# A change to a kernel

A Trainium2 kernel in raw Bass. Each change is traced through the code before it is run; then its result is given, and at the end why.

## The inputs

The reference program's inputs, by name, type and shape:

~~~text
x: float32 [32, 64, 128]
ctx_1024: float32 [32, 1601, 128]
mask_BxS2_bf1: bool [32, 1601]
L0_xattn_self_out_w: float32 [128, 128]
L0_xattn_self_out_b: float32 [128]
L0_xattn_cross_in_w: float32 [384, 128]
L0_xattn_cross_in_b: float32 [384]
L0_xattn_cross_out_w: float32 [128, 128]
L0_xattn_cross_out_b: float32 [128]
L0_xattn_ln1_g: float32 [128]
L0_xattn_ln1_b: float32 [128]
L0_xattn_ln2_g: float32 [128]
L0_xattn_ln2_b: float32 [128]
L0_xattn_ln3_g: float32 [128]
L0_xattn_ln3_b: float32 [128]
L0_xattn_ffn_w1: float32 [512, 128]
L0_xattn_ffn_b1: float32 [512]
L0_xattn_ffn_w2: float32 [128, 512]
L0_xattn_ffn_b2: float32 [128]
L0_attn_Wq: float32 [128, 128]
L0_attn_Wk: float32 [128, 128]
L0_attn_Wv: float32 [128, 128]
L0_attn_Wo: float32 [128, 128]
L0_attn_fmq_w: float32 [16, 16]
L0_attn_fmq_b: float32 [16]
L0_attn_fmk_w: float32 [16, 16]
L0_attn_fmk_b: float32 [16]
L0_attn_rms_w: float32 [16]
L0_ffn_Wr: float32 [128, 8]
L0_ffn_br: float32 [8]
L0_ffn_W1: float32 [8, 128, 192]
L0_ffn_b1: float32 [8, 192]
L0_ffn_W2: float32 [8, 192, 128]
L0_ffn_b2: float32 [8, 128]
L1_xattn_Wq: float32 [1024, 128]
L1_xattn_Wkv: float32 [2048, 128]
L1_xattn_Wout: float32 [128, 1024]
L1_xattn_b_out: float32 [128]
L1_attn_wq: float32 [128, 128]
L1_attn_bq: float32 [128]
L1_attn_wk: float32 [128, 128]
L1_attn_bk: float32 [128]
L1_attn_wv: float32 [128, 128]
L1_attn_bv: float32 [128]
L1_attn_wg: float32 [128, 128]
L1_attn_bg: float32 [128]
L1_attn_wo: float32 [128, 128]
L1_attn_bo: float32 [128]
L1_attn_wd: float32 [16, 128]
L1_attn_bd: float32 [16]
L1_attn_gamma: float32 [128]
L1_attn_beta: float32 [128]
L1_ffn_Wr: float32 [128, 8]
L1_ffn_br: float32 [8]
L1_ffn_W1: float32 [8, 128, 512]
L1_ffn_b1: float32 [8, 512]
L1_ffn_W2: float32 [8, 128, 512]
L1_ffn_b2: float32 [8, 512]
L1_ffn_W3: float32 [8, 512, 128]
L1_ffn_b3: float32 [8, 128]
~~~

## The kernel

This version passes the check below. Parts that the changes do not touch are left out, as marked.

~~~python
from contextlib import ExitStack
import numpy as np
import concourse.bass as bass
from concourse import mybir
P = 128
B, L, D = 32, 64, 128
S = 1601
PAIRS = B // 2
G = 4
GROUPS = PAIRS // G
H = 16
HD = D // H
HP = H // 2
LH = 8
LD = D // LH
XD = 64
HR = 32
HV = HD + 1
STEPS = 7
E = 8
F0 = 512
F1 = 192
F2 = 512
U1 = E * F1 // P
FT = F2 // P
TOPU = 5
PAD = 8 - TOPU
EPS = 1e-5
BIG = 3.0e38
GONE = -1.0e30
# ... lines 31 to 38 left out
AX = mybir.AxisListType.X
STAGES = 9
def layout(items):
    at, n = {}, 0
    for name, w in items:
        at[name] = (n, w)
        n += w
# ... lines 46 to 52 stand in the diff
R_ITEMS = [("self_out_b", D), ("c_out_b", D), ("ln1_g", D), ("ln1_b", D), ("ln2_g", D), ("ln2_b", D),
           ("ln3_g", D), ("ln3_b", D), ("ffn_b2", D), ("rms", D), ("x_b", D), ("a_bv", D), ("a_bg", D),
           ("a_bo", D), ("a_g", D), ("a_b", D), ("br1", E), ("br2", E), ("a_bd", H)]
R_AT, R_N = layout(R_ITEMS)
C_ITEMS = [("ident", P), ("head8", H), ("head16", LH), ("stack", L), ("half", 2), ("avg64", P), ("avg512", P),
# ... lines 58 to 61 left out
def constants():
# ... lines 63 to 72 left out
    row = p % L
# ... lines 74 to 77 left out
    row = p % HR
# ... lines 79 to 105 left out
def build(nc, A, out, stages=STAGES):
    ctx = ExitStack()
    with ctx:
        c = Shared()
        c.nc, c.A, c.out = nc, A, out
        c.sem = lambda name: ctx.enter_context(nc.semaphore(name))
        sb = lambda name, shape, dt=F32: ctx.enter_context(nc.sbuf_tensor(name, shape, dt))
        c.ps = ctx.enter_context(nc.psum_tensor("banks", [P, 8, 512], F32))
        c.w = sb("weights", [P, W_N])
        c.r = sb("rows", [P, R_N])
        c.c = sb("consts", [P, C_N])
        c.x = sb("x", [P, PAIRS, D])
        c.y = sb("y", [P, PAIRS, D])
        c.xT = sb("xT", [P, PAIRS + 1, D])
        c.o = sb("o", [P, PAIRS, D])
        c.fold = sb("fold", [P, H, D])
        c.foldv = sb("foldv", [P, H, D])
        c.one = sb("one", [P, 1])
        c.dec = sb("minus_5_ln2", [P, 1])
# ... lines 125 to 130 stand in the diff
            s, n = W_AT[name]
            return c.w[:, s + a:s + (n if b is None else b)]
        def R(name):
            s, n = R_AT[name]
            return c.r[:, s:s + n]
        def C(name):
            s, n = C_AT[name]
            return c.c[:, s:s + n]
        c.W, c.R, c.C = W, R, C
        c.loaded = ctx.enter_context(nc.semaphore("inputs_loaded"))
        c.stored = ctx.enter_context(nc.semaphore("output_stored"))
# ... lines 142 to 144 left out
        for n, segment in enumerate(segments):
# ... lines 146 to 151 left out
            c.sem = new_sem
# ... lines 153 to 157 left out
def run_segment(c, parts, last):
    nc = c.nc
    before = []
    for m in parts:
        m.before, before = before, m.after
    with nc.Block() as block:
# ... lines 164 to 172 left out
        def _(sp):
# ... lines 174 to 180 left out
        def _(pe):
            run("pe", pe)
        @block.vector
        def _(dve):
            run("dve", dve)
        @block.scalar
        def _(act):
            run("act", act)
        @block.gpsimd
        def _(pool):
# ... lines 191 to 193 left out
        self.c, self.at = c, 0
    def f32(self, *shape):
        n = int(np.prod(shape))
        v = self.c.arena[:, self.at:self.at + n]
        self.at += n
        assert self.at <= self.c.ARENA, self.at
        if len(shape) > 1:
            names = "abcd"[:len(shape)]
            v = v.rearrange(f"p ({' '.join(names)}) -> p {' '.join(names)}", **dict(zip(names[1:], shape[1:])))
        return v
# ... lines 204 to 212 left out
def nth(g, j, per=G):
    return g * per + (j + 1)
def spread(ap, n, axis=2):
    if axis == 2:
        return ap.unsqueeze(2).to_broadcast([P, ap.shape[1], n])
    return ap.unsqueeze(1).to_broadcast([P, n, ap.shape[1]])
def setup(c):
    A = c.A
    m = Stage()
    constant = c.sem("constants_set")
    def sp(eng):
        eng.dma_start(c.w[:], A["weights"]).then_inc(c.loaded, 16)
        eng.dma_start(c.r[:], A["rows"]).then_inc(c.loaded, 16)
        eng.dma_start(c.c[:], A["consts"]).then_inc(c.loaded, 16)
        eng.dma_start(c.x[:], A["x"].rearrange("(i b) l d -> (b l) i d", b=2)).then_inc(c.loaded, 16)
    def pool(eng):
        eng.memset(c.xT[:, PAIRS, :], 0.0).then_inc(constant, 1)
# ... lines 230 to 237 stand in the diff
    dve.memset(c.spare[:, n:n + 1], 0.0)
    c.spared += 1
def wait_if(eng, sem, value):
    if value > 0:
        eng.wait_ge(sem, value)
class Norm:
    def __init__(self, c, k, name, affine=None):
        self.c, self.affine = c, affine
        self.stats = k.f32(G, 6)
        self.mv = k.f32(G, 2)
        self.rstd = k.f32(G, 1)
        self.s_stats, self.s_mv, self.s_rstd = (c.sem(f"{name}_{n}") for n in ("stats", "mean_var", "rstd"))
        self.log = k.f32(G)
        self.s_log = c.sem(f"{name}_log")
        self.ready = c.sem(f"{name}_ready")
        if affine:
            self.s_n, self.s_g = c.sem(f"{name}_normed"), c.sem(f"{name}_scaled")
    def dve(self, eng, g, src, dst, wait=None):
        for j in range(G):
            if wait:
                wait(j)
            eng.bn_stats(self.stats[:, j, :], src(j)).then_inc(self.s_stats, 1)
# ... lines 260 to 263 left out
        last = self.s_n if self.affine else self.ready
# ... lines 265 to 276 left out
    def act(self, eng, g):
        eng.wait_ge(self.s_mv, g * G + G)
        eng.activation(self.log, self.mv[:, :, 1], ACT.Ln, bias=self.c.eps[:, 0:1]).then_inc(self.s_log, 1)
        eng.wait_ge(self.s_log, g + 1)
        eng.activation(self.rstd[:, :, 0], self.log, ACT.Exp, scale=-0.5).then_inc(self.s_rstd, 1)
class Turn:
    def __init__(self, c, name):
        self.c = c
        self.ps, self.ready = c.sem(f"{name}_psum"), c.sem(f"{name}_ready")
    def pe(self, eng, g, src, bank, made):
        for j in range(G):
            eng.wait_ge(made, nth(g, j))
            eng.transpose(bank(j), src(j), self.c.C("ident")).then_inc(self.ps, 1)
    def act(self, eng, g, bank, dst, **kw):
        for j in range(G):
            eng.wait_ge(self.ps, nth(g, j))
            eng.activation(dst(j), bank(j), ACT.Identity if kw else ACT.Copy, **kw).then_inc(self.ready, 1)
# ... lines 294 to 296 left out
        self.spread = k.f32(G, 2, H * L)
# ... lines 298 to 366 left out
def self_attention(c):
    m = Stage()
    k = Carver(c)
    xn, xT = k.f32(G, D), k.f32(G, D)
    sc = k.f32(G, H, L + PAD)
    rest = k.f32(G, H, L + PAD)
    m8 = k.f32(G, H, 8)
    pr = k.f32(G, H * L)
    den, rden = k.f32(G, H), k.f32(G, H)
    on, oT, t = k.f32(G, D), k.f32(G, D), k.f32(G, D)
    pre, ln1 = Norm(c, k, "sa_pre"), Norm(c, k, "sa_ln1", ("ln1_g", "ln1_b"))
    turn, turno, turny = Turn(c, "sa_xT"), Turn(c, "sa_oT"), Turn(c, "sa_yT")
    mix = HeadMix(c, k, "sa")
    s = {n: c.sem(f"sa_{n}") for n in ("sentinels", "scores_copied", "top8", "marked", "shifted", "exps", "probs",
                                       "sums", "recips", "heads", "proj", "added", "biased", "y_kept")}
# ... lines 382 to 409 left out
                eng.tensor_reduce(den[:, j, :], heads(pr[:, j, :]), AX, ALU.add).then_inc(s["sums"], 1)
# ... lines 411 to 426 left out
    def pe(eng):
        for g in range(GROUPS):
            wait_if(eng, turny.ready, g * G)
            turn.pe(eng, g, rows(xn), A_, pre.ready)
            mix.pe_values(eng, g, rows(xT), turn.ready, c.C("ident"))
            mix.pe_scores(eng, g, rows(xT), turn.ready, None)
            mix.pe_turn(eng, g, rows(pr), s["probs"], s["scores_copied"])
            mix.pe_mix(eng, g)
            turno.pe(eng, g, rows(on), B_, s["heads"])
            for j in range(G):
                eng.wait_ge(turno.ready, nth(g, j))
                eng.matmul(A_(j), oT[:, j, :], c.W("self_out"), start=True, stop=True).then_inc(s["proj"], 1)
            turny.pe(eng, g, rows(on), B_, ln1.ready)
# ... lines 440 to 456 left out
    def pool(eng):
        for g in range(GROUPS):
            mix.pool_spread(eng, g, rows(xT), turn.ready)
            for j in range(G):
                eng.wait_ge(s["top8"], nth(g, j))
                eng.tensor_tensor(heads(pr[:, j, :]), sc[:, j, :, 0:L],
                                  m8[:, j, :, PAD:PAD + 1].to_broadcast([P, H, L]),
                                  ALU.subtract).then_inc(s["shifted"], 1)
            for j in range(G):
                eng.wait_ge(ln1.ready, nth(g, j))
                eng.tensor_copy(c.y[:, g * G + j, :], on[:, j, :]).then_inc(s["y_kept"], 1)
    m.engines = dict(pe=pe, dve=dve, act=act, pool=pool)
    m.after = [(turny.ready, PAIRS), (s["y_kept"], PAIRS)]
# ... lines 470 to 475 left out
    ctxT = k.f32(2, S)
# ... lines 477 to 480 left out
    pr = k.f32(4, 1024)
# ... lines 482 to 488 left out
    sem = lambda n: c.sem(f"x0_{n}")
# ... lines 490 to 769 left out
        eng.tensor_copy(unit, c.C("ident")).then_inc(unit_made, 1)
# ... lines 771 to 845 left out
    m.engines = dict(sp=sp, pool=pool, pe=pe, dve=dve, act=act)
    m.after = [(f_out, PAIRS * UNITS)]
    return m
def rows(buf):
    return lambda j: buf[:, j, :]
def feed_forward(c):
# ... lines 852 to 854 left out
    x2T, hT = k.f32(G * P), k.f32(F0 // P, G * P)
    ln2, ln3 = Norm(c, k, "ff_ln2", ("ln2_g", "ln2_b")), Norm(c, k, "ff_ln3", ("ln3_g", "ln3_b"))
    turn = Turn(c, "ff_xT")
# ... lines 858 to 878 left out
    def act(eng):
        for g in range(GROUPS):
            wait_if(eng, s["x_ready"], g * G)
            for j in range(G):
                eng.activation(oT[:, j, :], c.o[:, g * G + j, :], ACT.Identity,
                               bias=c.W("c_bv")).then_inc(s["o_copied"], 1)
            ln2.act(eng, g)
            turn.act(eng, g, B_, lambda j: x2T[:, j * P:(j + 1) * P])
            for f in range(F0 // P):
                eng.wait_ge(s["hidden_psum"], g * (F0 // P) + f + 1)
                eng.activation(hT[:, f, :], c.ps[:, f, :], ACT.Gelu, bias=c.W("ffn_b1", f, f + 1)).then_inc(s["hidden"], 1)
            ln3.act(eng, g)
# ... lines 891 to 909 left out
                eng.tensor_tensor(x, x, t[:, j, :], ALU.add).then_inc(s["x_ready"], 1)
    m.engines = dict(pe=pe, dve=dve, act=act)
    m.after = [(s["x_ready"], PAIRS)]
    return m
def linear_attention(c):
# ... lines 915 to 917 left out
    xn, xT = k.f32(G, D), k.f32(G, D)
    qf, kf, v = k.f32(G, 2, P), k.f32(G, 2, P), k.f32(G, D)
    qs = k.f32(G, 2, 2, LH * L)
    at = k.f32(G, LH * L)
    sq, on, oT = k.f32(G, D), k.f32(G, D), k.f32(G, D)
    ss, lg, rr = k.f32(G, LH), k.f32(G, LH), k.f32(G, LH)
    pre, turn, turno = Norm(c, k, "la_pre"), Turn(c, "la_xT"), Turn(c, "la_oT")
# ... lines 925 to 961 left out
    def act(eng):
# ... lines 963 to 968 left out
        for g in range(GROUPS):
            pre.act(eng, g)
            turn.act(eng, g, A_, rows(xT))
            for j in range(G):
                eng.wait_ge(s["proj"], nth(g, j))
                for dst, at_, b in ((qf, 0, "l_bq"), (kf, P, "l_bk")):
                    src = c.ps[:, 2 * j + 1, at_:at_ + P]
                    eng.activation(dst[:, j, 0, :], src, ACT.Exp, bias=c.W(b)).then_inc(s["features"], 1)
                    eng.activation(dst[:, j, 1, :], src, ACT.Exp, scale=-1.0,
                                   bias=nb[:, 0:1] if b == "l_bq" else nb[:, 1:2]).then_inc(s["features"], 1)
# ... lines 979 to 987 left out
    def pool(eng):
        for g in range(GROUPS):
            for j in range(G):
                for f in range(2):
                    eng.wait_ge(s["features"], g * 5 * G + 5 * j + 1 + f)
                    for b in range(2):
                        eng.tensor_tensor(qs[:, j, f, b, :].rearrange("p (h q) -> p h q", h=LH),
                                          spread(qf[:, j, f, b * L:(b + 1) * L], LH, 1), spread(c.C("head16"), L),
                                          ALU.mult).then_inc(s["spread"], 1)
    def dve(eng):
        for g in range(GROUPS):
            pre.dve(eng, g, lambda j: c.x[:, g * G + j, :], rows(xn))
            for j in range(G):
                eng.wait_ge(s["attn_psum"], nth(g, j))
                eng.tensor_tensor(at[:, j, :].rearrange("p (h q) -> p h q", h=LH),
                                  c.ps[:, 2 * j, :].rearrange("p (h q) -> p h q", h=LH),
                                  spread(c.C("causal"), LH, 1), ALU.mult).then_inc(s["attn"], 1)
            for j in range(G):
                eng.wait_ge(s["squares"], nth(g, j))
                eng.tensor_reduce(ss[:, j, :], heads(sq[:, j, :], LH), AX, ALU.add).then_inc(s["sums"], 1)
            eng.wait_ge(s["rstd"], g + 1)
            for j in range(G):
                eng.tensor_tensor(heads(on[:, j, :], LH), heads(B_(j), LH), spread(rr[:, j, :], LD),
                                  ALU.mult).then_inc(s["scaled"], 1)
            for j in range(G):
                eng.wait_ge(s["scaled"], nth(g, j))
                eng.tensor_tensor(on[:, j, :], on[:, j, :], c.R("rms"), ALU.mult).then_inc(s["heads"], 1)
            for j in range(G):
                eng.wait_ge(s["out_psum"], nth(g, j))
                x = c.x[:, g * G + j, :]
                eng.tensor_tensor(x, B_(j), x, ALU.add).then_inc(s["x_ready"], 1)
    m.engines = dict(pe=pe, dve=dve, act=act, pool=pool)
    m.after = [(s["x_ready"], PAIRS)]
    return m
def mixture(c, layer):
# ... lines 1023 to 1226 stand in the diff
def queries_1(c):
    m = Stage()
    k = Carver(c)
    w = k.f32(4, HP * D)
    xn = k.f32(G, D)
    pre, turn = Norm(c, k, "q1_pre"), Turn(c, "q1_xT")
    s = {n: c.sem(f"q1_{n}") for n in ("w_loaded", "fold_psum", "folded")}
    def sp(eng):
        eng.dma_start(w.rearrange("p a n -> p (a n)"), c.A["xw"]).then_inc(s["w_loaded"], 16)
    def pe(eng):
        eng.wait_ge(s["w_loaded"], 16)
        for a in range(2):
            if a == 1:
                eng.wait_ge(s["folded"], 4)
            for q in range(4):
                for h2 in range(2):
                    r = slice(h2 * XD, (h2 + 1) * XD)
                    for x in range(2):
                        hp = 2 * q + x
                        mm = eng.matmul(c.ps[:, 2 * q + h2, x * D:(x + 1) * D], w[r, 2 * a, hp * D:(hp + 1) * D],
                                        w[r, 2 * a + 1, hp * D:(hp + 1) * D], start=True, stop=True)
                mm.then_inc(s["fold_psum"], 1)
        eng.wait_ge(s["folded"], 8)
        for g in range(GROUPS):
            turn.pe(eng, g, rows(xn), lambda j: c.ps[:, 2 * j, 0:P], pre.ready)
    def act(eng):
        for a, dst in ((0, c.fold), (1, c.foldv)):
            for q in range(4):
                eng.wait_ge(s["fold_psum"], 4 * a + q + 1)
                eng.activation(dst[:, 4 * q:4 * q + 4, :].rearrange("p (x h) d -> p h x d", h=2),
                               c.ps[:, 2 * q:2 * q + 2, 0:2 * D].rearrange("p h (x d) -> p h x d", x=2),
                               ACT.Copy).then_inc(s["folded"], 1)
        for g in range(GROUPS):
            pre.act(eng, g)
            turn.act(eng, g, lambda j: c.ps[:, 2 * j, 0:P], lambda j: c.xT[:, g * G + j, :])
    def dve(eng):
        for g in range(GROUPS):
            pre.dve(eng, g, lambda j: c.x[:, g * G + j, :], rows(xn), wait=lambda j: wait_if(eng, turn.ready, g * G))
    m.engines = dict(sp=sp, pe=pe, dve=dve, act=act)
    m.after = [(turn.ready, PAIRS), (s["folded"], 8)]
    return m
def cross_attention_1(c):
    m = Stage()
    scale = XD ** -0.5
    T = HP
    TILES = B * T
    k = Carver(c)
    ctxT = k.f32(2, S)
# ... lines 1275 to 1277 left out
    sm = k.f32(4, S)
# ... lines 1279 to 1286 left out
    acc = k.f32(2, D)
    first_acc = k.f32(D)
    sem = lambda n: c.sem(f"x1_{n}")
    two = lambda n: [sem(f"{n}{i}") for i in range(2)]
    ctxT_loaded, mask_loaded, ctx_loaded = two("ctxT_loaded"), two("mask_loaded"), two("ctx_loaded")
    ctx_high, ctx_split, hidden = sem("ctx_high"), sem("ctx_split"), sem("mask_ready")
    q_ps, q_made, q_high, q_split = sem("q_psum"), sem("q_made"), sem("q_high"), sem("q_split")
    scored, taken = [sem("scores_a"), sem("scores_b")], [sem("scores_taken_a"), sem("scores_taken_b")]
    shift, exps = sem("shift_ready"), sem("probs_ready")
    t_ps, t_act, t_dve = sem("turned_psum"), sem("turned_by_act"), sem("turned_by_dve")
    mixed, u_made = sem("mixed_pair"), sem("mix_copied")
    bias_ready, y_ps, recips, y_added = sem("bias_ready"), sem("y_psum"), sem("recips"), sem("y_added")
    f_ps, out_made = sem("out_psum"), sem("out_made")
    chunks = [(0, 512), (512, 1024), (1024, 1536), (1536, S)]
    halves = [(0, 1024), (1024, S)]
# ... lines 1302 to 1304 left out
    def sp(eng):
# ... lines 1306 to 1316 left out
    def pool(eng):
        one = lambda n: c.one[:].to_broadcast([P, n])
        for bt in range(B):
            b = bt % 2
            eng.wait_ge(ctxT_loaded[b], bt // 2 * 16 + 16)
            wait_if(eng, scored[1], (bt - 1) * T)
            eng.tensor_tensor(ch[:, b, 0:S], ctxT[:, b, :], one(S), ALU.mult).then_inc(ctx_high, 1)
            eng.wait_ge(ctx_high, bt + 1)
            eng.tensor_tensor(cl[:, b, 0:S], ctxT[:, b, :], ch[:, b, 0:S], ALU.subtract).then_inc(ctx_split, 1)
            eng.wait_ge(mask_loaded[b], bt // 2 * 16 + 16)
            wait_if(eng, taken[1], (bt - 1) * T)
            eng.tensor_scalar(hide[:, b, :], mrow8[:, b, 0:S], -1.0, -GONE, ALU.add, ALU.mult).then_inc(hidden, 1)
            eng.wait_ge(q_made, bt * 2 + 2)
            eng.tensor_tensor(qh[:, b, :], qf, one(H * L), ALU.mult).then_inc(q_high, 1)
            eng.wait_ge(q_high, bt + 1)
            eng.tensor_tensor(ql[:, b, :], qf, qh[:, b, :], ALU.subtract).then_inc(q_split, 1)
    def pe(eng):
# ... lines 1334 to 1338 left out
        def scores(g, half):
            b, hp = g // T % 2, g % T
# ... lines 1341 to 1352 left out
        def turn(g, gr):
# ... lines 1354 to 1427 left out
        at = g % 2 * P
# ... lines 1429 to 1519 left out
    m.engines = dict(sp=sp, pool=pool, pe=pe, dve=dve, act=act)
    m.after = [(out_made, B)]
    return m
def rotary_attention(c):
# ... lines 1524 to 1526 left out
    xn, xT = k.f32(G, D), k.f32(G, D)
# ... lines 1528 to 1532 left out
    rs, ms = k.f32(G, H), k.f32(G, H)
    pre, turn, turno = Norm(c, k, "ra_pre"), Turn(c, "ra_xT"), Turn(c, "ra_oT")
# ... lines 1535 to 1585 left out
    def act(eng):
# ... lines 1587 to 1590 left out
        for g in range(GROUPS):
# ... lines 1592 to 1598 left out
            steps(eng, ["decay_p"], g, lambda j: eng.activation(dk[:, j, :], dk[:, j, :], ACT.Exp, scale=-8.0 * LN2,
                                                                bias=c.dec[:, 0:1]).then_inc(s["decay_x"], 1))
            steps(eng, ["decay_x"], g, lambda j: eng.activation(dk[:, j, :], dk[:, j, :], ACT.Ln, scale=-1.0,
                                                                bias=c.one[:, 0:1]).then_inc(s["decay"], 1))
            steps(eng, ["shifted"], g, lambda j: eng.activation(sc[:, j, :], sc[:, j, :], ACT.Exp).then_inc(s["exps"], 1))
# ... lines 1604 to 1611 left out
    def pool(eng):
        for g in range(GROUPS):
            mix.pool_spread(eng, g, rows(kT), s["qk"])
            def dist(j):
                for x in range(2):
                    eng.tensor_tensor(heads(dd[:, j, x * 512:(x + 1) * 512], LH), spread(c.C("dist"), LH, 1),
                                      spread(dk[:, j, x * LH:(x + 1) * LH], L), ALU.mult).then_inc(s["dist"], 1)
            steps(eng, ["decay"], g, dist)
    def dve(eng):
        for g in range(GROUPS):
            wait_if(eng, turno.ready, g * G)
            pre.dve(eng, g, lambda j: c.x[:, g * G + j, :], rows(xn))
            def biased(j):
# ... lines 1625 to 1665 left out
            steps(eng, ["exps"], g, lambda j: eng.tensor_reduce(den[:, j, :], heads(sc[:, j, :]), AX,
                                                                ALU.add).then_inc(s["sums"], 1))
            steps(eng, ["sums"], g, lambda j: eng.reciprocal(rden[:, j, :], den[:, j, :]).then_inc(s["recips"], 1))
# ... lines 1669 to 1672 left out
            steps(eng, ["recips"], g, attn)
            steps(eng, ["heads"], g, lambda j: eng.tensor_tensor(on[:, j, :], on[:, j, :], c.R("a_bv"),
                                                                 ALU.add).then_inc(s["attn"], 1))
            steps(eng, ["attn"], g, lambda j: eng.tensor_reduce(rs[:, j, :], heads(on[:, j, :]), AX,
                                                                ALU.add).then_inc(s["rowsum"], 1))
            steps(eng, ["mu_psum"], g, lambda j: eng.tensor_tensor(heads(on[:, j, :]), heads(on[:, j, :]),
                  spread(c.ps[:, 2 * j + 1, 0:H], HD), ALU.subtract).then_inc(s["centred"], 1))
            steps(eng, ["centred"], g, lambda j: eng.tensor_tensor(gz[:, j, :], on[:, j, :], on[:, j, :],
                                                                   ALU.mult).then_inc(s["sqs"], 1))
            steps(eng, ["sqs"], g, lambda j: eng.tensor_reduce(ms[:, j, :], heads(gz[:, j, :]), AX,
                                                               ALU.add).then_inc(s["sqsum"], 1))
            steps(eng, ["rstd"], g, lambda j: eng.tensor_tensor(heads(on[:, j, :]), heads(on[:, j, :]),
                  spread(rs[:, j, :], HD), ALU.mult).then_inc(s["normed"], 1))
            steps(eng, ["normed"], g, lambda j: eng.tensor_tensor(on[:, j, :], on[:, j, :], c.R("a_g"),
                                                                  ALU.mult).then_inc(s["g1"], 1))
            steps(eng, ["g1"], g, lambda j: eng.tensor_tensor(on[:, j, :], on[:, j, :], c.R("a_b"),
                                                              ALU.add).then_inc(s["g2"], 1))
            steps(eng, ["g2"], g, lambda j: eng.tensor_tensor(on[:, j, :], on[:, j, :], ge[:, j, :],
                                                              ALU.mult).then_inc(s["gated"], 1))
            def out(j):
                x = c.x[:, g * G + j, :]
                eng.tensor_tensor(x, B_(j), x, ALU.add).then_inc(s["x_ready"], 1)
            steps(eng, ["out_psum"], g, out)
    m.engines = dict(pe=pe, dve=dve, act=act, pool=pool)
    m.after = [(s["x_ready"], PAIRS)]
# ... lines 1698 to 1704 stand in the diff
    from concourse import mybir as _mybir
    from concourse.bass_utils import run_bass_kernel_spmd as _run
    v = {n: _np.asarray(a) for n, a in inputs.items()}
    f = _np.float32
    def rows_of(a, n=P):
        t = a.shape[0] // n
# ... lines 1711 to 1720 stand in the diff
            z[i * LD:(i + 1) * LD, i * LD:(i + 1) * LD] = a
        return z
    ciw, cib = v["L0_xattn_cross_in_w"], v["L0_xattn_cross_in_b"]
    kq = _np.zeros((P,), int)
    wq, bq = _np.zeros((P, 4, P), f), _np.zeros((P, 4), f)
    for rt in range(2):
        for s4 in range(4):
            for r2 in range(2):
                e = (8 * (s4 // 2) + 4 * rt + 2 * (s4 % 2) + r2) * HD
                at = L * rt + HD * r2
                kq[at + 2 * HD * s4:at + 2 * HD * s4 + HD] = e + _np.arange(HD)
                for part in range(3):
                    to = at + 2 * HD * part
                    wq[:, s4, to:to + HD] = ciw[e:e + HD].T
                    bq[to:to + HD, s4] = cib[e:e + HD]
    w = dict(self_out=v["L0_xattn_self_out_w"].T, c_wq=wq, c_wk=ciw[D + kq].T, c_wv=ciw[2 * D:].T,
             c_out=v["L0_xattn_cross_out_w"].T, ffn1=v["L0_xattn_ffn_w1"].T, ffn2=rows_of(v["L0_xattn_ffn_w2"].T),
# ... lines 1738 to 1745 stand in the diff
             l_bq=col(v["L0_attn_fmq_b"]), l_bk=col(v["L0_attn_fmk_b"]),
             a_bq=col(v["L1_attn_bq"]), a_bk=col(v["L1_attn_bk"]))
    r = dict(self_out_b="L0_xattn_self_out_b", c_out_b="L0_xattn_cross_out_b", ln1_g="L0_xattn_ln1_g",
             ln1_b="L0_xattn_ln1_b", ln2_g="L0_xattn_ln2_g", ln2_b="L0_xattn_ln2_b", ln3_g="L0_xattn_ln3_g",
             ln3_b="L0_xattn_ln3_b", ffn_b2="L0_xattn_ffn_b2", rms="L0_attn_rms_w", x_b="L1_xattn_b_out",
             a_bv="L1_attn_bv", a_bg="L1_attn_bg", a_bo="L1_attn_bo", a_g="L1_attn_gamma", a_b="L1_attn_beta",
             br1="L0_ffn_br", br2="L1_ffn_br", a_bd="L1_attn_bd")
    row = lambda a, n: _np.tile(a, n // a.shape[0])
    ctx = v["ctx_1024"]
    a = dict(
        x=v["x"], ctx=ctx, ctxT=_np.ascontiguousarray(ctx.transpose(0, 2, 1)),
        mask=v["mask_BxS2_bf1"].view(_np.uint8),
# ... lines 1758 to 1764 stand in the diff
                                                 v["L1_xattn_Wout"].T)], 1),
    )
    nc = _bacc.Bacc("TRN2", target_bir_lowering=False, num_devices=1)
    arrays, args = {}, {}
    for name in _INS:
        arr = _np.ascontiguousarray(a[name])
        arrays[f"in_{name}"] = arr
        args[name] = nc.dram_tensor(f"in_{name}", arr.shape, _mybir.dt.from_np(arr.dtype), kind="ExternalInput").ap()
# ... lines 1773 to 1776 left out
~~~

## The check

Each version is built for the chip and then run in the instruction-level simulator with its race detector on. The run must end, and the outputs must be finite and agree with the reference within bounds. A version can fail by a data race, a semaphore race, a deadlock, NaN or inf, wrong values, a read of memory that it has not written, or a refusal by the build. The simulator fills memory that was never written with NaN and refuses most reads of bytes that still belong to an earlier tile. The race detector takes semaphore waits and drains, with what follows from them, as order. Queue order serves between TensorE's matmuls and transposes, except in the row-tile case below; on another engine it does not order a compute instruction's write after an earlier compute instruction's read, whatever the distance. It also counts as data races, when nothing orders them, two engines on one PSUM bank and 32-partition quadrant, reads included; two matmuls from different row tiles of one tiling mode into one bank and quadrant; and two Pool instructions in which different Q7 cores both read or both write the same 16 partitions, the cores being counted from each operand's start partition. A wait on an engine's compute instruction covers its earlier compute instructions. Most reads of SBUF or PSUM bytes last written under another tensor's name are refused, padding included.

## Change 1, to the kernel above

~~~diff
--- before.py
+++ after.py
@@ -46,7 +46,7 @@
     return at, n
 W_ITEMS = [("self_out", D), ("c_wq", 4 * P), ("c_wk", P), ("c_wv", D), ("c_out", D), ("ffn1", F0), ("ffn2", F0),
            ("l_wq", D), ("l_wk", D), ("l_wv", D), ("l_wo", D), ("l_fq", D), ("l_fk", D),
-           ("r1", E), ("r2", E), ("m1_b1", U1), ("m1_b2", D), ("m2_b1", E * FT), ("m2_b2", E * FT), ("m2_b3", D),
+           ("r1", E), ("r2", E), ("m1_b1", U1), ("m2_b1", E * FT), ("m2_b2", E * FT),
            ("a_wq", D), ("a_wqT", D), ("a_wk", D), ("a_wkT", D), ("a_wv", D), ("a_wg", D), ("a_wo", D), ("a_wd", H),
            ("c_bq", 4), ("c_bk", 1), ("c_bv", 1), ("ffn_b1", F0 // P), ("l_bq", 1), ("l_bk", 1), ("a_bq", 1), ("a_bk", 1)]
 W_AT, W_N = layout(W_ITEMS)
@@ -125,6 +125,7 @@
         c.spare = sb("spare", [P, 64])
         c.spared = 0
         c.eps = sb("eps", [P, 1])
+        c.power = sb("minus_half", [P, 1])
         c.ARENA = 33000
         c.arena = sb("arena", [P, c.ARENA])
         def W(name, a=0, b=None):
@@ -230,8 +231,9 @@
         eng.memset(c.one[:], 1.0).then_inc(constant, 1)
         eng.memset(c.dec[:], -5.0 * LN2).then_inc(constant, 1)
         eng.memset(c.eps[:], EPS).then_inc(constant, 1)
+        eng.memset(c.power[:], -0.5).then_inc(constant, 1)
     m.engines = dict(sp=sp, pool=pool)
-    m.after = [(c.loaded, 64), (constant, 4)]
+    m.after = [(c.loaded, 64), (constant, 5)]
     return m
 def settle(c, dve):
     n = c.spared % 64
@@ -1023,204 +1025,204 @@
     m = Stage()
     nm = f"m{layer}"
     k = Carver(c)
+    N = PAIRS
     if layer == 1:
-        w1, w2 = k.f32(E * F1), k.f32(U1 * D)
+        w1, w2, w3 = k.f32(E * F1), None, k.f32(2 * E * D)
         units, bias, router, row = U1, "m1_b1", "r1", "br1"
+        need = lambda e: [(3 * e // 2, 2 * e), (3 * e // 2 + 1, 2 * e + 1)]
     else:
         w1, w2, w3 = k.f32(E * F2), k.f32(E * F2), k.f32(E * FT * D)
         units, bias, router, row = E * FT, "m2_b1", "r2", "br2"
-    xn, xT = k.f32(G, D), k.f32(G * P)
-    lg, nm_, ex, sm, rs = k.f32(G, E), k.f32(G, 1), k.f32(G, E), k.f32(G, 1), k.f32(G, 1)
+        need = lambda e: [(e * FT + f, e * FT + f) for f in range(FT)]
+    bo = k.f32(G * D)
+    xn = k.f32(N, D)
+    stats, mv, var, rstd = k.f32(N, 6), k.f32(N, 2), k.f32(N), k.f32(N)
+    lg, ex, sm, rs = k.f32(N, E), k.f32(N, E), k.f32(N), k.f32(N)
     NS = 6
-    pr, rest, m8 = k.f32(G, E + NS), k.f32(G, E + NS), k.f32(G, 8)
-    comb, combT = k.f32(G, E), k.f32(G, P)
+    pr, rest, m8 = k.f32(N, E + NS), k.f32(N, E + NS), k.f32(N, 8)
+    comb, combT = k.f32(N, E), k.f32(P)
     NH = 4
     hT = k.f32(NH, G * P)
     gate = k.f32(2, G * P) if layer == 2 else None
-    acc = k.f32(G, D)
-    pre, turn = Norm(c, k, f"{nm}_pre"), Turn(c, f"{nm}_xT")
-    names = ["w_loaded", "sentinels", "logits", "biased", "max", "exps", "recips", "probs", "top8", "marked", "chosen",
-             "comb", "combT_psum", "combT", "bias_psum", "acc", "out_psum", "x_ready", "gate"]
+    names = ["w_loaded", "sentinels", "stats", "mean_var", "var", "rstd", "normed", "turned_psum", "xT", "logits", "biased",
+             "max", "shifted", "exps", "sums", "recips", "probs", "top8", "marked", "chosen", "comb", "combT_psum", "combT",
+             "bias_psum", "bias_added", "hidden_psum", "gate", "hidden", "out_psum", "out_added"]
     s = {n: c.sem(f"{nm}_{n}") for n in names}
-    hp = [c.sem(f"{nm}_hidden_psum{i}") for i in range(2)]
-    hr = [c.sem(f"{nm}_hidden{i}") for i in range(NH)]
     A = c.A
-    nw = 2 if layer == 1 else 3
-    def parts(e):
-        if layer == 2:
-            return [(e * FT + f, 0, P) for f in range(FT)]
-        a = e * F1
-        return [(a // P, 0, P), (a // P + 1, 0, P // 2)] if a % P == 0 else [(a // P, P // 2, P // 2), (a // P + 1, 0, P)]
+    last_use = {u: e for e in range(E) for u, _ in need(e)}
+    xT = lambda g: c.xT[:, g * G:(g + 1) * G, :].rearrange("p i d -> p (i d)")
     def sp(eng):
-        eng.dma_start(w1, A[f"{nm}w1"]).then_inc(s["w_loaded"], 16)
-        eng.dma_start(w2, A[f"{nm}w2"]).then_inc(s["w_loaded"], 16)
-        if layer == 2:
-            eng.dma_start(w3, A["m2w3"]).then_inc(s["w_loaded"], 16)
-    LG = lambda j: c.ps[:, 1, j * E:(j + 1) * E]
-    CT = lambda j: c.ps[0:E, 2, j * P:(j + 1) * P]
-    BI = lambda j: c.ps[:, 3, j * P:(j + 1) * P]
-    uses = [[u for u in range(units) if u % NH == q] for q in range(NH)]
-    last_use = {}
-    first_use = {}
-    for e in range(E):
-        for u, _, _ in parts(e):
-            last_use[u] = e
-            first_use.setdefault(u, e)
+        for w, name in (((w1, "m1w1"), (w3, "m1w2"), (bo, "m1bo")) if layer == 1 else
+                        ((w1, "m2w1"), (w2, "m2w2"), (w3, "m2w3"), (bo, "m2bo"))):
+            eng.dma_start(w, A[name]).then_inc(s["w_loaded"], 16)
+    nw = 3 if layer == 1 else 4
     def pe(eng):
+        for g in range(GROUPS):
+            for j in range(G):
+                i = g * G + j
+                eng.wait_ge(s["normed"], i + 1)
+                mm = eng.transpose(c.ps[:, g, j * P:(j + 1) * P], xn[:, i, :], c.C("ident"))
+            mm.then_inc(s["turned_psum"], 1)
+        for g in range(GROUPS):
+            eng.wait_ge(s["xT"], g + 1)
+            for j in range(G):
+                i = g * G + j
+                mm = eng.matmul(c.ps[:, 6, i * E:(i + 1) * E], c.xT[:, i, :], c.W(router), start=True, stop=True)
+        mm.then_inc(s["logits"], 1)
         eng.wait_ge(s["w_loaded"], 16 * nw)
-        for g in range(GROUPS):
-            wait_if(eng, s["x_ready"], g * G)
-            turn.pe(eng, g, rows(xn), lambda j: c.ps[:, 4 + j, 0:P], pre.ready)
-            eng.wait_ge(turn.ready, g * G + G)
-            for j in range(G):
-                mm = eng.matmul(LG(j), xT[:, j * P:(j + 1) * P], c.W(router), start=True, stop=True)
-            mm.then_inc(s["logits"], 1)
-            for j in range(G):
-                eng.wait_ge(s["comb"], nth(g, j))
-                mm = eng.transpose(CT(j), comb[:, j, :], c.C("ident"))
-            mm.then_inc(s["combT_psum"], 1)
-            eng.wait_ge(s["combT"], g + 1)
-            for j in range(G):
-                mm = eng.matmul(BI(j), combT[0:E, j, :], c.W("m1_b2" if layer == 1 else "m2_b3")[0:E, :], start=True, stop=True)
-            mm.then_inc(s["bias_psum"], 1)
-            eng.wait_ge(s["acc"], g * (E + 1) * G + G)
-            def hidden(u):
-                w = slice(u * P, (u + 1) * P)
-                if layer == 1:
-                    bk = u % 2
-                    wait_if(eng, hr[(u - 2) % NH], prev_count(g, u, 2))
-                    eng.matmul(c.ps[:, bk, :], w1[:, w], xT, start=True, stop=True).then_inc(hp[bk], 1)
-                else:
-                    bk = 2 * (u % 2)
-                    wait_if(eng, hr[(u - 2) % NH], prev_count(g, u, 2))
-                    eng.matmul(c.ps[:, bk, :], w1[:, w], xT, start=True, stop=True)
-                    eng.matmul(c.ps[:, bk + 1, :], w2[:, w], xT, start=True, stop=True).then_inc(hp[u % 2], 1)
-            def prev_count(g, u, back):
-                v = u - back
-                per = len(uses[v % NH])
-                return g * per + v // NH + 1 if v >= 0 else g * per
-            done = 0
+        def hidden(g, u):
+            n = g * units + u
+            w = slice(u * P, (u + 1) * P)
+            wait_if(eng, s["hidden"], n - 1)
+            if layer == 1:
+                eng.matmul(c.ps[:, n % 2, :], w1[:, w], xT(g), start=True, stop=True).then_inc(s["hidden_psum"], 1)
+            else:
+                bk = 2 * (n % 2)
+                eng.matmul(c.ps[:, bk, :], w1[:, w], xT(g), start=True, stop=True)
+                eng.matmul(c.ps[:, bk + 1, :], w2[:, w], xT(g), start=True, stop=True).then_inc(s["hidden_psum"], 1)
+        def results(g, e):
+            n = g * E + e
+            wait_if(eng, s["out_added"], n - 1)
+            eng.wait_ge(s["hidden"], g * units + need(e)[-1][0] + 1)
+            for j in range(G):
+                for x, (u, wo) in enumerate(need(e)):
+                    mm = eng.matmul(c.ps[:, 4 + e % 2, j * P:(j + 1) * P], hT[:, (g * units + u) % NH, j * P:(j + 1) * P],
+                                    w3[:, wo * D:(wo + 1) * D], start=x == 0, stop=x == len(need(e)) - 1)
+            mm.then_inc(s["out_psum"], 1)
+        def biases(g):
+            if g == 0:
+                eng.wait_ge(s["comb"], 1)
+                eng.transpose(c.ps[:, 7, 0:P], comb.rearrange("p i e -> p (i e)"), c.C("ident")).then_inc(s["combT_psum"], 1)
+                eng.wait_ge(s["combT"], 1)
+            else:
+                eng.wait_ge(s["bias_added"], g)
+            r = slice(g * G * E, (g + 1) * G * E)
+            eng.matmul(c.ps[:, 6, :], combT[r, :], bo[r, :], start=True, stop=True).then_inc(s["bias_psum"], 1)
+        ahead = 0
+        for g in range(GROUPS):
             for e in range(E):
-                need = max(u for u, _, _ in parts(e))
-                while done <= min(need + 1, units - 1):
-                    hidden(done)
-                    done += 1
-                for u, _, _ in parts(e):
-                    eng.wait_ge(hr[u % NH], g * len(uses[u % NH]) + u // NH + 1)
-                if e >= 2:
-                    eng.wait_ge(s["acc"], g * (E + 1) * G + G * (e - 1) + G)
-                ps = parts(e)
-                for j in range(G):
-                    for n, (u, r0, nr) in enumerate(ps):
-                        wo = w2 if layer == 1 else w3
-                        mm = eng.matmul(c.ps[:, 4 + e % 2, j * P:(j + 1) * P], hT[r0:r0 + nr, u % NH, j * P:(j + 1) * P],
-                                        wo[r0:r0 + nr, u * D:(u + 1) * D], start=n == 0, stop=n == len(ps) - 1)
-                mm.then_inc(s["out_psum"], 1)
-    def free_hidden(eng, g, u):
-        v = u - NH
+                while ahead < GROUPS * units and ahead <= g * units + need(e)[-1][0] + 1:
+                    hidden(ahead // units, ahead % units)
+                    ahead += 1
+                results(g, e)
+                if e == 1:
+                    biases(g)
+    def free_hidden(eng, n):
+        v = n - NH
         if v >= 0:
-            eng.wait_ge(s["out_psum"], g * E + last_use[v] + 1)
-        else:
-            wait_if(eng, s["out_psum"], g * E)
+            eng.wait_ge(s["out_psum"], v // units * E + last_use[v % units] + 1)
     def act(eng):
         for g in range(GROUPS):
-            pre.act(eng, g)
-            turn.act(eng, g, lambda j: c.ps[:, 4 + j, 0:P], lambda j: xT[:, j * P:(j + 1) * P])
-            for j in range(G):
-                eng.wait_ge(s["max"], nth(g, j))
-                eng.activation(ex[:, j, :], lg[:, j, :], ACT.Exp, bias=nm_[:, j, :],
-                               accum_out=sm[:, j, :]).then_inc(s["exps"], 1)
-            eng.wait_ge(s["combT_psum"], g + 1)
-            eng.activation(combT[0:E, :, :], c.ps[0:E, 2, :].rearrange("p (j n) -> p j n", j=G), ACT.Copy).then_inc(s["combT"], 1)
-            for u in range(units):
-                per2 = units // 2
-                eng.wait_ge(hp[u % 2], g * per2 + u // 2 + 1)
-                if layer == 1:
-                    free_hidden(eng, g, u)
-                    eng.activation(hT[:, u % NH, :], c.ps[:, u % 2, :], ACT.Gelu,
-                                   bias=c.W(bias, u, u + 1)).then_inc(hr[u % NH], 1)
-                else:
-                    if u >= 2:
-                        eng.wait_ge(hr[(u - 2) % NH], g * len(uses[0]) + (u - 2) // NH + 1)
-                    eng.activation(gate[:, u % 2, :], c.ps[:, 2 * (u % 2), :], ACT.Silu,
-                                   bias=c.W(bias, u, u + 1)).then_inc(s["gate"], 1)
+            eng.wait_ge(s["turned_psum"], g + 1)
+            eng.activation(xT(g), c.ps[:, g, :], ACT.Copy).then_inc(s["xT"], 1)
+        eng.wait_ge(s["shifted"], 1)
+        eng.activation(ex.rearrange("p i e -> p (i e)"), lg.rearrange("p i e -> p (i e)"), ACT.Exp).then_inc(s["exps"], 1)
+        def weights():
+            eng.wait_ge(s["combT_psum"], 1)
+            eng.activation(combT, c.ps[:, 7, 0:P], ACT.Copy).then_inc(s["combT"], 1)
+        for n in range(GROUPS * units):
+            u = n % units
+            if n == need(1)[-1][0] + 2:
+                weights()
+            eng.wait_ge(s["hidden_psum"], n + 1)
+            if layer == 1:
+                free_hidden(eng, n)
+                eng.activation(hT[:, n % NH, :], c.ps[:, n % 2, :], ACT.Gelu, bias=c.W(bias, u, u + 1)).then_inc(s["hidden"], 1)
+            else:
+                wait_if(eng, s["hidden"], n - 1)
+                eng.activation(gate[:, n % 2, :], c.ps[:, 2 * (n % 2), :], ACT.Silu,
+                               bias=c.W(bias, u, u + 1)).then_inc(s["gate"], 1)
+    def pool(eng):
+        eng.wait_ge(s["mean_var"], N)
+        eng.tensor_tensor(var, mv[:, :, 1], c.eps[:].to_broadcast([P, N]), ALU.add).then_inc(s["var"], 1)
+        eng.wait_ge(s["var"], 1)
+        eng.tensor_tensor(rstd, var, c.power[:].to_broadcast([P, N]), ALU.pow).then_inc(s["rstd"], 1)
     def dve(eng):
         eng.memset(pr[:, :, E:E + NS], BIG).then_inc(s["sentinels"], 1)
-        for g in range(GROUPS):
-            pre.dve(eng, g, lambda j: c.x[:, g * G + j, :], rows(xn))
-            eng.wait_ge(s["logits"], g + 1)
-            for j in range(G):
-                eng.tensor_tensor(lg[:, j, :], LG(j), c.R(row), ALU.add).then_inc(s["biased"], 1)
-            for j in range(G):
-                eng.wait_ge(s["biased"], nth(g, j))
-                eng.tensor_reduce(nm_[:, j, :], lg[:, j, :], AX, ALU.max, negate=True).then_inc(s["max"], 1)
-            if layer == 1:
-                for j in range(G):
-                    eng.wait_ge(s["exps"], nth(g, j))
-                    eng.reciprocal(rs[:, j, :], sm[:, j, :]).then_inc(s["recips"], 1)
-                for j in range(G):
-                    eng.wait_ge(s["recips"], nth(g, j))
-                    eng.tensor_scalar(pr[:, j, 0:E], ex[:, j, :], rs[:, j, :], None, ALU.mult).then_inc(s["probs"], 1)
-            else:
-                for j in range(G):
-                    eng.tensor_copy(pr[:, j, 0:E], lg[:, j, :]).then_inc(s["probs"], 1)
-            for j in range(G):
-                eng.wait_ge(s["sentinels"], 1)
-                eng.wait_ge(s["probs"], nth(g, j))
-                settle(c, eng)
-                eng.max(m8[:, j, :], pr[:, j, :]).then_inc(s["top8"], 1)
-            for j in range(G):
-                eng.wait_ge(s["top8"], nth(g, j))
-                settle(c, eng)
-                eng.match_replace(rest[:, j, :], m8[:, j, :], pr[:, j, :], GONE).then_inc(s["marked"], 1)
-            if layer == 1:
-                for j in range(G):
-                    eng.wait_ge(s["marked"], nth(g, j))
-                    eng.scalar_tensor_tensor(out=comb[:, j, :], in0=rest[:, j, 0:E], scalar=GONE / 2, in1=pr[:, j, 0:E],
-                                             op0=ALU.is_le, op1=ALU.mult).then_inc(s["comb"], 1)
-            else:
-                for j in range(G):
-                    eng.wait_ge(s["marked"], nth(g, j))
-                    eng.wait_ge(s["exps"], nth(g, j))
-                    eng.scalar_tensor_tensor(out=ex[:, j, :], in0=rest[:, j, 0:E], scalar=GONE / 2, in1=ex[:, j, :],
-                                             op0=ALU.is_le, op1=ALU.mult).then_inc(s["chosen"], 1)
-                for j in range(G):
-                    eng.wait_ge(s["chosen"], nth(g, j))
-                    eng.tensor_reduce(rs[:, j, :], ex[:, j, :], AX, ALU.add).then_inc(s["recips"], 1)
-                for j in range(G):
-                    eng.wait_ge(s["recips"], g * 2 * G + j + 1)
-                    eng.reciprocal(sm[:, j, :], rs[:, j, :]).then_inc(s["recips"], 1)
-                for j in range(G):
-                    eng.wait_ge(s["recips"], g * 2 * G + G + j + 1)
-                    eng.tensor_scalar(comb[:, j, :], ex[:, j, :], sm[:, j, :], None, ALU.mult).then_inc(s["comb"], 1)
-            eng.wait_ge(s["bias_psum"], g + 1)
-            for j in range(G):
-                eng.tensor_tensor(acc[:, j, :], BI(j), c.x[:, g * G + j, :], ALU.add).then_inc(s["acc"], 1)
-            def results(e):
-                eng.wait_ge(s["out_psum"], g * E + e + 1)
-                for j in range(G):
-                    eng.wait_ge(s["acc"], g * (E + 1) * G + e * G + j + 1)
-                    eng.scalar_tensor_tensor(out=acc[:, j, :], in0=c.ps[:, 4 + e % 2, j * P:(j + 1) * P],
-                                             scalar=comb[:, j, e:e + 1], in1=acc[:, j, :], op0=ALU.mult,
-                                             op1=ALU.add).then_inc(s["acc"], 1)
-            if layer == 2:
-                for u in range(units):
-                    if u % FT == 2 and u // FT >= 1:
-                        results(u // FT - 1)
-                    eng.wait_ge(s["gate"], g * units + u + 1)
-                    free_hidden(eng, g, u)
-                    eng.scalar_tensor_tensor(out=hT[:, u % NH, :], in0=c.ps[:, 2 * (u % 2) + 1, :],
-                                             scalar=c.W("m2_b2", u, u + 1), in1=gate[:, u % 2, :], op0=ALU.add,
-                                             op1=ALU.mult).then_inc(hr[u % NH], 1)
-                results(E - 1)
-            else:
-                for e in range(E):
-                    results(e)
-            for j in range(G):
-                eng.wait_ge(s["acc"], g * (E + 1) * G + E * G + j + 1)
-                eng.tensor_scalar(c.x[:, g * G + j, :], acc[:, j, :], 1.0, None, ALU.mult).then_inc(s["x_ready"], 1)
-    m.engines = dict(sp=sp, pe=pe, dve=dve, act=act)
-    m.after = [(s["x_ready"], PAIRS)]
+        for i in range(N):
+            eng.bn_stats(stats[:, i, :], c.x[:, i, :]).then_inc(s["stats"], 1)
+        for i in range(N):
+            eng.wait_ge(s["stats"], i + 1)
+            settle(c, eng)
+            eng.bn_aggr(mv[:, i, :], stats[:, i, :]).then_inc(s["mean_var"], 1)
+        eng.wait_ge(s["rstd"], 1)
+        for i in range(N):
+            eng.tensor_scalar(xn[:, i, :], c.x[:, i, :], mv[:, i, 0:1], rstd[:, i:i + 1], ALU.subtract,
+                              ALU.mult).then_inc(s["normed"], 1)
+        eng.wait_ge(s["logits"], 1)
+        eng.tensor_tensor(lg, c.ps[:, 6, 0:N * E].rearrange("p (i e) -> p i e", e=E),
+                          c.R(row).unsqueeze(1).to_broadcast([P, N, E]), ALU.add).then_inc(s["biased"], 1)
+        eng.wait_ge(s["biased"], 1)
+        if layer == 2:
+            eng.tensor_copy(pr[:, :, 0:E], lg).then_inc(s["probs"], 1)
+        eng.tensor_reduce(sm, lg, AX, ALU.max).then_inc(s["max"], 1)
+        eng.wait_ge(s["max"], 1)
+        eng.tensor_tensor(lg, lg, spread(sm, E), ALU.subtract).then_inc(s["shifted"], 1)
+        eng.wait_ge(s["exps"], 1)
+        if layer == 1:
+            eng.tensor_reduce(rs, ex, AX, ALU.add).then_inc(s["sums"], 1)
+            eng.wait_ge(s["sums"], 1)
+            eng.reciprocal(sm, rs).then_inc(s["recips"], 1)
+            eng.wait_ge(s["recips"], 1)
+            eng.tensor_tensor(pr[:, :, 0:E], ex, spread(sm, E), ALU.mult).then_inc(s["probs"], 1)
+        eng.wait_ge(s["sentinels"], 1)
+        eng.wait_ge(s["probs"], 1)
+        settle(c, eng)
+        for i in range(N):
+            last = eng.max(m8[:, i, :], pr[:, i, :])
+        last.then_inc(s["top8"], 1)
+        eng.wait_ge(s["top8"], 1)
+        settle(c, eng)
+        for i in range(N):
+            last = eng.match_replace(rest[:, i, :], m8[:, i, :], pr[:, i, :], GONE)
+        last.then_inc(s["marked"], 1)
+        eng.wait_ge(s["marked"], 1)
+        if layer == 1:
+            eng.scalar_tensor_tensor(out=comb, in0=rest[:, :, 0:E], scalar=GONE / 2, in1=pr[:, :, 0:E], op0=ALU.is_le,
+                                     op1=ALU.mult).then_inc(s["comb"], 1)
+        else:
+            eng.scalar_tensor_tensor(out=ex, in0=rest[:, :, 0:E], scalar=GONE / 2, in1=ex, op0=ALU.is_le,
+                                     op1=ALU.mult).then_inc(s["chosen"], 1)
+            eng.wait_ge(s["chosen"], 1)
+            eng.tensor_reduce(rs, ex, AX, ALU.add).then_inc(s["sums"], 1)
+            eng.wait_ge(s["sums"], 1)
+            eng.reciprocal(sm, rs).then_inc(s["recips"], 1)
+            eng.wait_ge(s["recips"], 1)
+            eng.tensor_tensor(comb, ex, spread(sm, E), ALU.mult).then_inc(s["comb"], 1)
+        eng.wait_ge(s["comb"], 1)
+        def results(g, e):
+            n = g * E + e
+            eng.wait_ge(s["out_psum"], n + 1)
+            wait_if(eng, s["out_added"], n)
+            for j in range(G):
+                i = g * G + j
+                x = c.x[:, i, :]
+                last = eng.scalar_tensor_tensor(out=x, in0=c.ps[:, 4 + e % 2, j * P:(j + 1) * P], scalar=comb[:, i, e:e + 1],
+                                                in1=x, op0=ALU.mult, op1=ALU.add)
+            last.then_inc(s["out_added"], 1)
+            if e == 1:
+                eng.wait_ge(s["bias_psum"], g + 1)
+                eng.wait_ge(s["out_added"], n + 1)
+                x = c.x[:, g * G:(g + 1) * G, :].rearrange("p i d -> p (i d)")
+                eng.tensor_tensor(x, c.ps[:, 6, :], x, ALU.add).then_inc(s["bias_added"], 1)
+        for g in range(GROUPS):
+            for e in range(E):
+                if layer == 2:
+                    for f in range(FT):
+                        n = g * units + e * FT + f
+                        if f == 2 and n > 2:
+                            results((n - FT) // units, e - 1 if e else E - 1)
+                        eng.wait_ge(s["gate"], n + 1)
+                        free_hidden(eng, n)
+                        eng.scalar_tensor_tensor(out=hT[:, n % NH, :], in0=c.ps[:, 2 * (n % 2) + 1, :],
+                                                 scalar=c.W("m2_b2", n % units, n % units + 1), in1=gate[:, n % 2, :],
+                                                 op0=ALU.add, op1=ALU.mult).then_inc(s["hidden"], 1)
+                else:
+                    results(g, e)
+        if layer == 2:
+            results(GROUPS - 1, E - 1)
+    m.engines = dict(sp=sp, pe=pe, dve=dve, act=act, pool=pool)
+    m.after = [(s["out_added"], GROUPS * E), (s["bias_added"], GROUPS)]
     return m
 def mixture_0(c):
     return mixture(c, 1)
@@ -1698,7 +1700,7 @@
     return m
 def mixture_1(c):
     return mixture(c, 2)
-_INS = ["x", "ctxT", "ctx", "mask", "weights", "rows", "consts", "m1w1", "m1w2", "m2w1", "m2w2", "m2w3", "xw"]
+_INS = ["x", "ctxT", "ctx", "mask", "weights", "rows", "consts", "m1w1", "m1w2", "m1bo", "m2w1", "m2w2", "m2w3", "m2bo", "xw"]
 def kernel(**inputs):
     import numpy as _np
     import concourse.bacc as _bacc
@@ -1711,10 +1713,17 @@
         return a.reshape(t, n, -1).transpose(1, 0, 2).reshape(n, -1)
     def col(a):
         return a.reshape(-1, 1) if a.shape[0] == P else _np.tile(a, P // a.shape[0]).reshape(-1, 1)
-    def top(a):
-        z = _np.zeros((P, a.shape[1]), f)
-        z[:a.shape[0]] = a
-        return z
+    def per_item(a):
+        z = _np.zeros((GROUPS, G, E, G, D), f)
+        for j in range(G):
+            z[:, j, :, j, :] = a
+        return z.reshape(P, G * D)
+    def halves(a):
+        z = _np.zeros((E, 2 * P, D), f)
+        for e in range(E):
+            at = e * F1 % P
+            z[e, at:at + F1] = a[e]
+        return rows_of(z.reshape(E * 2 * P, D))
     def blocks(a):
         z = _np.zeros((P, P), f)
         for i in range(LH):
@@ -1738,8 +1747,8 @@
              l_wq=v["L0_attn_Wq"], l_wk=v["L0_attn_Wk"], l_wv=v["L0_attn_Wv"].T, l_wo=v["L0_attn_Wo"].T,
              l_fq=blocks(v["L0_attn_fmq_w"].T), l_fk=blocks(v["L0_attn_fmk_w"].T),
              r1=v["L0_ffn_Wr"], r2=v["L1_ffn_Wr"], m1_b1=rows_of(v["L0_ffn_b1"].reshape(-1, 1)),
-             m1_b2=top(v["L0_ffn_b2"]), m2_b1=rows_of(v["L1_ffn_b1"].reshape(-1, 1)),
-             m2_b2=rows_of(v["L1_ffn_b2"].reshape(-1, 1)), m2_b3=top(v["L1_ffn_b3"]),
+             m2_b1=rows_of(v["L1_ffn_b1"].reshape(-1, 1)),
+             m2_b2=rows_of(v["L1_ffn_b2"].reshape(-1, 1)),
              a_wq=v["L1_attn_wq"], a_wqT=v["L1_attn_wq"].T, a_wk=v["L1_attn_wk"], a_wkT=v["L1_attn_wk"].T,
              a_wv=v["L1_attn_wv"].T, a_wg=v["L1_attn_wg"].T, a_wo=v["L1_attn_wo"].T, a_wd=v["L1_attn_wd"].T,
              c_bq=bq, c_bk=col(cib[D + kq]), c_bv=col(cib[2 * D:]), ffn_b1=rows_of(v["L0_xattn_ffn_b1"].reshape(-1, 1)),
@@ -1758,7 +1767,8 @@
         weights=_np.concatenate([w[n].reshape(P, width) for n, width in W_ITEMS], 1),
         rows=_np.broadcast_to(_np.concatenate([row(v[r[n]], width) for n, width in R_ITEMS])[None], (P, R_N)),
         consts=constants(),
-        m1w1=v["L0_ffn_W1"].transpose(1, 0, 2).reshape(P, E * F1), m1w2=rows_of(v["L0_ffn_W2"].reshape(E * F1, D)),
+        m1w1=v["L0_ffn_W1"].transpose(1, 0, 2).reshape(P, E * F1), m1w2=halves(v["L0_ffn_W2"]),
+        m1bo=per_item(v["L0_ffn_b2"]), m2bo=per_item(v["L1_ffn_b3"]),
         m2w1=v["L1_ffn_W1"].transpose(1, 0, 2).reshape(P, E * F2), m2w2=v["L1_ffn_W2"].transpose(1, 0, 2).reshape(P, E * F2),
         m2w3=rows_of(v["L1_ffn_W3"].reshape(E * F2, D)),
         xw=_np.concatenate([rows_of(t) for t in (v["L1_xattn_Wq"], v["L1_xattn_Wkv"][:H * XD], v["L1_xattn_Wkv"][H * XD:],
~~~

### Trace

1. The diff, hunk by hunk.
- `W_ITEMS` loses `m1_b2` and `m2_b3`; the weight packing loses them too, so `W_N` shrinks by 256.
- A new `c.power` [P, 1] is memset to -0.5 on Pool; `constant` goes from 4 to 5.
- `mixture` is rewritten for all N = 16 items at once. It has new carved buffers, `c.xT` as the transposed input, and banks 0-3 (transposes), 6 (logits, later biases), 7 (comb transpose), 0-1 or 0-3 (hidden) and 4-5 (results). It has a new Pool part, and results accumulate directly in `c.x`.
- `_INS` and the packing gain `m1bo` and `m2bo`; `m1w2` is padded by `halves`; `top` gives way to `per_item`.

2. Constants. There are five memsets on `constant` (xT pad, one, dec, eps, power), and `m.after` has 5. `c.power` is written under its own name in setup, before any reader. This closes.

3. Padded weights, layer 1. U1 = 8*192/128 = 12. `need(0)` = (0,0),(1,1); `need(1)` = (1,2),(2,3); `need(2)` = (3,4),(4,5); `need(7)` = (10,14),(11,15). `halves` places expert 1 at rows 64..255 of 256, matching columns 192..383 of the hidden units, which are units 1 (upper half) and 2. The other rows are zeros against finite Gelu values. `w3` is 2*8*128 = 2048 columns, and `rows_of` of 2048 rows gives 16*128 = 2048. The values agree.

4. Biases. `per_item` fills z[:, j, :, j, :] and reshapes to 128 by 512. `comb` flattened has columns i*8+e, so `combT` has partitions i*8+e. Rows g*32..g*32+31 against `bo` give the sum over e of comb*bias in the columns of item j. The row starts are 0, 32, 64 and 96, which the TensorE page of the Trainium skill allows for row groups. The result is right.

5. Do the four bias matmuls, from different row tiles into bank 6, collide? `biases(g)` for g > 0 does `eng.wait_ge(s["bias_added"], g)`; the DVE add for g-1 itself waits on `bias_psum`. They are therefore serial. The logits in bank 6 are read before `comb`, and `biases(0)` waits on `comb`. This closes.

6. Hidden banks. `hidden(g,u)` waits for `hidden` at n-1, which means unit n-2 is consumed and the same bank is free. The transposes in banks 0-3 were read by ACT before `xT` reached 4, which PE waits for in the logits loop. In layer 2 ACT's read of the gate bank precedes DVE's `hidden` increment through `s["gate"]`. This closes.

7. hT slots. Unit n waits `out_psum` for the last user of n-4. Layer 1, n = 4: v = 0, last_use 0, wait 1. For n = 12: v = 8, used by expert 5, wait 6. Layer 2, n = 32: v = 28, last_use 7, wait 8. Correct.

8. Can PE and ACT block each other at the comb transpose? Layer 1: `weights()` comes before n = 4; PE has issued units 0..3 before `results(0,1)` and `biases(0)`, and ACT needs only those four. Layer 2: `weights()` comes before n = 9; PE has issued 0..8. ACT's n = 8 needs `hidden` at 7, which DVE gives after `results(0,0)` at unit 6, and PE has issued that group of matmuls. No cycle.

9. DVE and PE in layer 2. `results(g,e-1)` runs at f == 2 of expert e. At g = 1, e = 0, n = 34: (34-4)//32 = 0, expert 7. PE's results n waits `out_added` at n-1, reached one expert earlier. After the last unit `results(3,7)` remains, giving 32 increments. No cycle.

10. Setup of the router. Pool waits for 16 `mean_var` increments, then `var`, then `rstd`, with a wait between. Its operands all start at partition 0, so each core keeps to its own partitions. `ALU.pow` on Pool: the Trainium skill does not say; nothing printed contradicts it. `lg` is rewritten in place after `max`, which covers the earlier layer 2 copy. `sm` is rewritten after `exps`, which follows `shifted`. The chain of single waits closes.

11. Space, layer 2: three weights 12288, bo 512, xn 2048, hT 2048, gate 1024 and about 1300 smaller words, near 19300 of 33000. This closes.

12. First writes to `c.x`. `results(0,0)` overwrites items that `bn_stats` and the normalising `tensor_scalar` read. It waits on `out_psum`, which PE raises after waiting for all 16 `normed`. Ordered.

13. Accumulation in `c.x`. Each result reads and writes x in place. `wait_if(eng, s["out_added"], n)` covers the previous result. At e == 1 there is one more access: after `eng.wait_ge(s["out_added"], n + 1)`, `eng.tensor_tensor(x, c.ps[:, 6, :], x, ALU.add).then_inc(s["bias_added"], 1)` reads and writes all four items of the group. Is the next result ordered after it?

14. Layer 1, g = 0. `results(0,1)`, n = 1, raises `out_added` to 2; the bias add follows and raises only `bias_added`. `results(0,2)`, n = 2, waits `out_psum` at 3 and `out_added` at 2. The value 2 was already reached before the bias add, so that wait covers instructions up to result 1 only.

15. Could `out_psum` at 3 carry the order? PE's `results(0,2)` waits `out_added` at 1 and `hidden` at 5. In layer 1 `hidden` comes from ACT, whose waits in the loop over the hidden units are `hidden_psum`, `out_psum` and `combT_psum`. `biases(0)` waits on `comb` and `combT`. PE's first wait on `bias_added` is in `biases(1)`, after `results(1,1)`. No chain leads from the bias add to result 2.

16. So DVE's result 2 reads x that the add writes, and writes x that the add reads and writes, with only queue order between them. The check says queue order outside TensorE does not order a write after an earlier read, whatever the distance. The VectorE page of the Trainium skill also warns that the pipeline drain does not make a same-engine read-after-write safe. The same gap stands at n = 10, 18 and 26.

17. Layer 2 at the same place: `results(g,1)` and the bias add run before unit 10, whose `hidden` increment comes from DVE. PE's `results(g,2)` waits `hidden` at g*32+12, so `out_psum` at g*8+3 follows the bias add. Layer 2 is ordered by this chain; layer 1 has none, as its `hidden` is ACT's.

18. Stage end: `m.after` has `out_added` 32 and `bias_added` 4, both reached. Nothing further is lost.

19. Weighing: values, capacity and progress close. The one fault is the missing order between the layer 1 bias add and the third expert's result on `c.x`. It lies in the program on every schedule, since no wait in the program covers it. The forecast is a data race in the first mixture, at the first group.

Verdict before the run: it fails with a data race (chance of passing: 6 in 100).

### Result

The version failed with a data race.

~~~text
RaceCondition: Single-core race (core 0)
READ(x) without proper synchronization with prior op WRITE(x) which is DVE instruction #2840, but this READ is only synchronized with DVE instructions through #2839.
Prior Instruction I-23036 : DVE TensorTensor wait:S[m1_out_added]>=2 out=[dt.float32@x_set:[[2048, 128], [1, 512]]] in=[dt.float32@banks_set+3072:[[4096, 128], [1, 512]], dt.float32@x_set:[[2048, 128], [1, 512]]] op=AluOpType.add  update:S[m1_bias_added]++1
Current Instruction I-23039 : DVE TensorScalarPtr wait:S[m1_out_added]>=2 out=[dt.float32@x_set:[[2048, 128], [1, 128]]] in=[dt.float32@banks_set+2048:[[4096, 128], [1, 128]], dt.float32@arena_set+7170:[[33000, 128], [1, 1]], dt.float32@x_set:[[2048, 128], [1, 128]]] op0=AluOpType.mult reverse0=False op1=AluOpType.add reverse1=False apply_transpose=False is_tensor_scalar_addr=False is_scalar_tensor_tensor=True is_tensor_tensor_scan=False negate_second_output=False 
~~~

## Trying a fix

Steps 13 to 16 found this fault. The write is DVE instruction #2840, I-23036, the bias add into `x`; the read is I-23039, the third expert's result. Its wait on `m1_out_added` at 2 covers DVE only through #2839. A wait on `bias_added` directly after the add supplies the order for every group.

~~~diff
--- before.py
+++ after.py
@@ -1206,4 +1206,5 @@
                 x = c.x[:, g * G:(g + 1) * G, :].rearrange("p i d -> p (i d)")
                 eng.tensor_tensor(x, c.ps[:, 6, :], x, ALU.add).then_inc(s["bias_added"], 1)
+                eng.wait_ge(s["bias_added"], g + 1)
         for g in range(GROUPS):
             for e in range(E):
~~~

The add of group g raises `bias_added` to g + 1, so DVE's next result on the same items starts after its read and write of `x`. The wait needs only an instruction already issued on DVE, hence it adds no cycle, and no count or space changes. Layer 2 was already ordered and is merely guarded too. What remains is the risk of a second fault in the rewritten mixture or its packing, hidden by the early stop in layer 1. Chance of passing: 87 in 100.

The patched version passed the check.

The pass confirms that the wait after the bias add removes the reported race, and no second fault showed; the patched version was not run on a chip. The patch cures the fault at all four groups. In layer 2, already ordered by step 17's chain, the wait also holds unit `g * units + 10` on DVE until the add completes, an order that the check does not need there. The code shows no other place to mend.

## Why change 1 failed

The check's rule decides: queue order on DVE orders nothing here, so each in-place update of the same items of `x` needs a wait or an explicit drain that covers the one before. The VectorE page of the Trainium skill agrees: DRAIN does not make a same-engine read-after-write safe. Before the change the bias add raised `acc` itself, and each result waited for `g * (E + 1) * G + e * G + j + 1`, a count that included it.

Chip harm is unclear, not run: in the page's measurement the writer's last columns were stale and one intervening operation removed it, whereas this reader starts at the head of a 512-element write, and the tail is read only after three more operations.

The trace in hindsight. The forecast before the run was right. Steps 13 to 16 decided it, and they hold. For n = 10, 18 and 26 the same reading of the code holds; the message shows only the first pair. Step 17's layer 2 chain is not in the message, but recounts: `hidden` at g*32+12 follows the add queued before unit 10. Step 10 left `ALU.pow` on Pool open; the failing run got past it in layer 1 and the patched version in both layers, in the simulator only.

To carry over. When a change puts an extra in-place update with its own semaphore between links of an accumulation, check that the next link waits on that semaphore, or on a signal that proves the update complete, or comes after an explicit drain behind the update, because the chain's old count is met before the update. Check each branch apart, since another engine's signals may carry the order in one layer only.
